# A change to a kernel

A Trainium2 kernel in raw Bass. Each change is traced through the code before it is run; then its result is given, and at the end why.

## The inputs

The reference program's inputs, by name, type and shape:

~~~text
x: float32 [64, 128, 512]
cond_512: float32 [64, 256]
L0_cond_k_aff_w: float32 [512, 256]
L0_cond_k_aff_b: float32 [512]
L0_cond_k_w: float32 [512, 512]
L0_cond_k_b: float32 [512]
L0_cond_o_aff_w: float32 [512, 256]
L0_cond_o_aff_b: float32 [512]
L0_cond_o_w: float32 [512, 512]
L0_cond_o_b: float32 [512]
L1_cond_W_dec: float32 [256, 15390]
L1_cond_b_dec: float32 [15390]
L1_cond_V: float32 [30, 512]
~~~

## The kernel

This version passes the check below. Parts that the changes do not touch are left out, as marked.

~~~python
import concourse.bass as bass
from concourse import mybir
from contextlib import ExitStack
def cond_resid_kernel(
    nc: bass.Bass,
    x: bass.AP,
    cond: bass.AP,
    k_aff_w: bass.AP,
    k_aff_b: bass.AP,
    k_w: bass.AP,
    k_b: bass.AP,
    o_aff_w: bass.AP,
    o_aff_b: bass.AP,
    o_w: bass.AP,
    o_b: bass.AP,
    W_dec: bass.AP,
    b_dec: bass.AP,
    V: bass.AP,
    out: bass.AP,
):
    f32 = mybir.dt.float32
    f32r = mybir.dt.float32r
    bf16 = mybir.dt.bfloat16
    ALU = mybir.AluOpType
    ACT = mybir.ActivationFunctionType
    AX = mybir.AxisListType
    B, N, F = x.shape
    S = cond.shape[1]
    K = V.shape[0]
    H = 16
    D = F // H
    P = 128
    Q = 4
    T = B // Q
    KT = F // P
    ST = S // P
    TOK = Q * N
    GG = N // 8
    E = 2 * H
    DQ = 2
    KP = 32
    SCALE = float(D) ** -0.5
    EPS = 1e-8
    BIG = 1e30
    COLS = H * N
    SK, DK, SO, DO = range(4)
    NPAR = 4 * KT * Q
    ctx = ExitStack()
    with ctx:
        def sb(name, shape, dt=f32):
            return ctx.enter_context(nc.sbuf_tensor(name, shape, dt))
        def sem(name):
            return ctx.enter_context(nc.semaphore(name))
        arena = sb("arena", [P, 8192 + 6 * 2048 + 2048 + 3 * 2048])
        at = [0]
        def cut(n):
            at[0] += n
            return arena[:, at[0] - n:at[0]]
        blockdiag = cut(8192)
        x1t = cut(2048)
        aq = cut(2048)
        an = cut(2048)
        pr = cut(2048)
        vt = cut(2048)
        yb = cut(2048)
        xtok = cut(2048)
        xtb = cut(6144)
        bd = blockdiag.rearrange("p (c m) -> p c m", c=Q)
        bd_scores = blockdiag.rearrange("p (q c e g) -> p q c e g", q=Q, c=4, e=E)
        bd_probs = blockdiag.rearrange("p (c g q e) -> p c g q e", c=Q, g=GG, q=Q)
        kn_v = x1t.rearrange("p (m q n) -> p m q n", m=KT, q=Q)
        kq_v = aq.rearrange("p (e c g) -> p e c g", e=E, c=4)
        kq_s = aq.rearrange("p (m k n) -> p m k n", m=KT, k=4)
        v_v = vt.rearrange("p (g q d) -> p g q d", g=GG, q=Q)
        aq_v = aq.rearrange("p (e c g) -> p e c g", e=E, c=4)
        aq_s = aq.rearrange("p (m k n) -> p m k n", m=KT, k=4)
        an_v = an.rearrange("p (m q n) -> p m q n", m=KT, q=Q)
        x1_v = x1t.rearrange("p (m q n) -> p m q n", m=KT, q=Q)
        yb_v = yb.rearrange("p (q f) -> p q f", q=Q)
        xtok_v = xtok.rearrange("p (q f) -> p q f", q=Q)
        xtb_v = xtb.rearrange("p (s m q n) -> p s m q n", s=3, m=KT, q=Q)
        hi = sb("hi", [P, KT, TOK], f32r)
        lo = sb("lo", [P, KT, TOK], f32r)
        w_hi = [sb(f"w_hi{n}", [P, KT, F], f32r) for n in range(2)]
        w_lo = [sb(f"w_lo{n}", [P, KT, F], f32r) for n in range(2)]
        md = sb("md", [P, GG * Q, 32], f32r)
        rmax = sb("rmax", [P, GG * Q])
        par = sb("par", [P, T, NPAR])
        pst = sb("pst", [P, 3, NPAR])
        ubias = sb("ubias", [P, T])
        ub_st = sb("ub_st", [P, 3])
# ... lines 92 to 95 left out
        v_lo = sb("v_lo", [P, Q, F], f32r)
        kp = sb("kp", [P, 4, E, GG])
        ident = sb("ident", [P, P])
        eye32 = sb("eye32", [P, 32])
        ones_bd = sb("ones_bd", [P, P])
        neg_bd = sb("neg_bd", [P, P], f32r)
        mask_l = sb("mask_l", [2, P], bf16)
        mask_r = sb("mask_r", [2, TOK], bf16)
        aff_b = sb("aff_b", [P, 2, KT])
# ... lines 105 to 119 left out
        CI = 8
        CH = P // CI
        CC = CI * K
        NC = 4
        wc = [arena[:, 12288 + 4 * CC * n:12288 + 4 * CC * (n + 1)].rearrange("p (m h c) -> p m h c", m=ST, h=2)
              for n in range(NC)]
        u_raw = xtb[:, 2048:2048 + P * K]
        us = [a.rearrange("p (t q k) -> p t q k", t=T, q=Q)
              for a in (vt, yb, an, pr)]
        u_dram = nc.dram_tensor("u_scratch", [T, P, KT, Q, KP], f32)
        Gp = ctx.enter_context(nc.psum_tensor("Gp", [P, 4, TOK], f32))
        Wp = ctx.enter_context(nc.psum_tensor("Wp", [P, 4, TOK], f32))
        def g_bank(j):
            return Gp[:, j, :]
        def w_bank(j):
            return Wp[:, j, :]
# ... lines 136 to 138 left out
        ld_wc = [sem(f"ld_wc{n}") for n in range(NC)]
        st_u = [sem("st_u0"), sem("st_u1")]
        made_ident, made_masks, padded = sem("made_ident"), sem("made_masks"), sem("padded")
        cst = sem("cst")
        cst_part = sem("cst_part")
        zeroed = sem("zeroed")
        pe_ct, act_ct = sem("pe_ct"), sem("act_ct")
        pe_aff, act_aff = sem("pe_aff"), sem("act_aff")
        pe_sty, dve_sty, act_sty = sem("pe_sty"), sem("dve_sty"), sem("act_sty")
        pe_w, act_whi, act_wsq, dve_wlo = sem("pe_w"), sem("act_whi"), sem("act_wsq"), sem("dve_wlo")
        pe_dem, dve_dem, pool_style = sem("pe_dem"), sem("dve_dem"), sem("pool_style")
        dve_sum, act_root, dve_newton = sem("dve_sum"), sem("act_root"), sem("dve_newton")
        act_ln, act_rec, dve_zlo = sem("act_ln"), sem("act_rec"), sem("dve_zlo")
        act_vhi, dve_vlo = sem("act_vhi"), sem("dve_vlo")
        pe_ul, act_ul = sem("pe_ul"), sem("act_ul")
        pe_u, act_u, pe_ut, dve_u, dve_pad, dve_clear = (
# ... lines 155 to 157 left out
        k0_moved = sem("k0_moved")
        k_moved, a_moved = sem("k_moved"), sem("a_moved")
        stored = [sem(f"stored{b}") for b in range(Q)]
        pe_t, pe_q, pe_s, pe_m, pe_d, pe_v, pe_pv, pe_o, pe_z, pe_y, pe_x = (
            sem(n) for n in ("pe_t", "pe_q", "pe_s", "pe_m", "pe_d", "pe_v", "pe_pv", "pe_o", "pe_z", "pe_y", "pe_x"))
        pe_hilo = sem("pe_hilo")
        act_hi, act_xtb, act_k, act_v, act_exp, act_aq, act_ahi, act_z, act_y, act_bp = (
            sem(n) for n in ("act_hi", "act_xtb", "act_k", "act_v", "act_exp", "act_aq", "act_ahi", "act_z", "act_y", "act_bp"))
        dve_lo, dve_max, dve_div, dve_bp, dve_bs, dve_alo, dve_x1, dve_out, dve_kp = (
            sem(n) for n in ("dve_lo", "dve_max", "dve_div", "dve_bp", "dve_bs", "dve_alo", "dve_x1", "dve_out", "dve_kp"))
        pool_md, pool_par, pool_ub = sem("pool_md"), sem("pool_par"), sem("pool_ub")
        def steps(eng, body):
            for t in (0, 1):
                body(t, t % 3, True, True, t >= 1)
            with eng.Fori(0, (T - 4) // 3) as triple:
                for n in range(2, 5):
                    body(3 * triple + n, n % 3, True, True, True)
            for t in (T - 2, T - 1, T):
                body(t, t % 3, t < T - 1, t < T, True)
        def later(t):
            return type(t) is not int or t >= 2
        block = ctx.enter_context(nc.Block())
        @block.sync
        def _(sp):
# ... lines 182 to 184 left out
            for w, a in enumerate((k_aff_b, o_aff_b)):
                sp.dma_start(aff_b[:, w, :], a.rearrange("(t p) -> p t", p=P),
                             allow_slow_non_contiguous=True).then_inc(ld_small, 16)
            for w, a in enumerate((k_w, o_w)):
                sp.dma_start(w_in[w], a.rearrange("(t p) i -> p t i", p=P)).then_inc(ld_w[w], 16)
            for w, a in enumerate((k_b, o_b)):
                sp.dma_start(bias[:, w, :], a.rearrange("(t p) -> p t", p=P),
                             allow_slow_non_contiguous=True).then_inc(ld_bias, 16)
            for n in range(2 * CH):
                pair, ch = n // CH, n % CH
# ... lines 195 to 209 left out
            def body(t, r, nxt, cur, prev):
                static = type(t) is int
                at_once = (lambda v: v) if static else sp.to_reg
                t_of_next, k_of_next = at_once(4 * (t + 2)), at_once(4 * (t + 2))
                aq_made, tiles_before = at_once(4 * (t + 1)), at_once(4 * t)
                a_moves, steps_before = at_once(256 * t), at_once(t)
                outs = [at_once(4 * (t - 1) + b + 1) for b in range(Q)]
                if nxt:
                    if not static or t < T - 2:
                        sp.wait_ge(pe_t, t_of_next)
                        sp.dma_start(xtok_v, x[bass.ds(Q * (t + 2), Q)].rearrange("q n f -> n q f")).then_inc(x_in, 16)
                    sp.wait_ge(act_k, k_of_next)
                    if prev:
                        sp.wait_ge(a_moved, a_moves)
                    for k in range(4):
                        for q in range(Q):
                            sp.dma_start(kq_s[D * q:D * (q + 1), :, k, :], kn_v[D * k:D * (k + 1), :, q, :])\
                              .then_inc(k_moved, 16)
                if cur:
                    sp.wait_ge(act_aq, aq_made)
                    if prev:
                        sp.wait_ge(act_ahi, tiles_before)
                        sp.wait_ge(dve_alo, tiles_before)
                    for k in range(4):
                        for q in range(Q):
                            sp.dma_start(an_v[D * k:D * (k + 1), :, q, :], aq_s[D * q:D * (q + 1), :, k, :])\
                              .then_inc(a_moved, 16)
                    if prev:
                        sp.wait_ge(pe_z, steps_before)
                    sp.dma_start(ust[:, :, :, :], u_dram[t]).then_inc(u_in, 16)
                if prev:
                    for b in range(Q):
                        sp.wait_ge(dve_out, outs[b])
                        sp.dma_start(out[Q * (t - 1) + b], yb_v[:, b, :]).then_inc(stored[b], 16)
# ... lines 244 to 247 left out
        def _(pool):
            pool.memset(ident[:, :], 0.0).then_inc(cst_part, 1)
            pool.wait_ge(cst_part, 1)
            pool.affine_select(out=ident[:, :], in_=ident[:, :], compare_op=ALU.not_equal, fill=1.0, base=0,
                               pattern=[[-1, P]], channel_multiplier=1).then_inc(made_ident, 1)
# ... lines 253 to 269 left out
            pool.tensor_copy(pst[:, 0, KT * Q:2 * KT * Q], par[:, 0, KT * Q:2 * KT * Q]).then_inc(pool_style, 1)
            pool.wait_ge(dve_dem, 2)
            pool.tensor_copy(pst[:, 0, 2 * KT * Q:NPAR], par[:, 0, 2 * KT * Q:NPAR]).then_inc(pool_par, 1)
            pool.memset(ones_bd[:, :], 0.0).then_inc(cst_part, 1)
            pool.memset(neg_bd[:, :].bitcast(f32), 0.0).then_inc(cst_part, 1)
            pool.memset(mask_l[:, :], 0.0).then_inc(cst_part, 1)
            pool.memset(mask_r[:, :], -BIG).then_inc(cst_part, 1)
            pool.wait_ge(cst_part, 5)
            for m, fill in ((mask_l, 1.0), (mask_r, 0.0)):
                v = m[:, :].rearrange("k (a e) -> k a e", e=2)
                pool.affine_select(out=v, in_=v, compare_op=ALU.not_equal, fill=fill, base=0,
                                   pattern=[[0, v.shape[1]], [-1, 2]], channel_multiplier=1).then_inc(made_masks, 1)
            for q in range(Q):
                r = slice(32 * q, 32 * (q + 1))
                pool.memset(ones_bd[r, r], 1.0).then_inc(cst, 1)
                pool.memset(neg_bd[r, r].bitcast(f32), -1.0).then_inc(cst, 1)
                pool.tensor_copy(eye32[r, :], ident[r, r]).then_inc(cst, 1)
            pool.wait_ge(cst, 12)
            pool.wait_ge(act_k, 4)
            for k in range(4):
                for q in range(Q):
                    pool.dma_start(kq_s[D * q:D * (q + 1), :, k, :], kn_v[D * k:D * (k + 1), :, q, :])\
                        .then_inc(k0_moved, 16)
            pool.wait_ge(act_ul, 1)
            def body(t, r, nxt, cur, prev):
                if nxt:
                    if later(t):
                        pool.wait_ge(dve_x1, 4 * (t - 1))
                    pool.tensor_copy(pst[:, (r + 1) % 3, :],
                                     par[:, bass.ds(t + 1, 1), :].rearrange("p a n -> p (a n)")).then_inc(pool_par, 1)
                if cur:
                    if later(t):
                        pool.wait_ge(dve_zlo, t - 1)
                    pool.tensor_copy(ub_st[:, r:r + 1], ubias[:, bass.ds(t, 1)]).then_inc(pool_ub, 1)
                    for j in range(4):
                        pool.wait_ge(dve_max, 4 * t + j + 1)
                        if prev:
                            pool.wait_ge(pe_m, 4 * (t - 1) + j + 1)
                        c = slice(16 * j, 16 * (j + 1))
                        pool.tensor_tensor(md[:, c, :], rmax[:, c].unsqueeze(2).to_broadcast([P, 16, 32]),
                                           eye32[:, :].unsqueeze(1).to_broadcast([P, 16, 32]), ALU.mult)\
                            .then_inc(pool_md, 1)
            steps(pool, body)
        @block.tensor
        def _(pe):
# ... lines 315 to 334 left out
            def u_chunk(n):
                pe.wait_ge(ld_wc[n % NC], 32 * (n // NC + 1))
                if n >= 2:
                    pe.wait_ge(act_u, n - 1)
                for m in range(ST):
                    for h in range(2):
                        last = pe.matmul(w_bank(2 + n % 2)[B * h:B * (h + 1), 0:CC], ct[:, m, :], wc[n % NC][:, m, h, :],
                                         start=(m == 0), stop=(m == ST - 1))
                last.then_inc(pe_u, 1)
            def transpose_u(pair):
                pe.wait_ge(act_u, CH * (pair + 1))
                for n in range(8):
                    if pair or n >= 4:
                        pe.wait_ge(dve_u, 2 * (8 * pair + n - 3))
                    else:
                        pe.wait_ge(act_k, n + 1)
                    for k in range(4 * n, min(4 * n + 4, K)):
                        last = pe.transpose(g_bank(n % 4)[:, (k % 4) * P:(k % 4 + 1) * P],
                                            u_raw.rearrange("p (i k) -> p i k", k=K)[:, :, k], ident[:, :])
                    last.then_inc(pe_ut, 1)
            def demodulation(w, o):
                if o == 0:
                    pe.wait_ge(act_wsq, 4 * (w + 1))
                    pe.wait_ge(dve_sty, 2)
                for i in range(KT):
                    last = pe.matmul(w_bank(w)[:, o * B:(o + 1) * B], w_sq[w][:, i, o * P:(o + 1) * P],
                                     sty2[:, w, i, :], start=(i == 0), stop=(i == KT - 1))
                if o == KT - 1:
                    last.then_inc(pe_dem, 1)
# ... lines 364 to 403 left out
            for m in range(KT):
                def bank_free(m):
                    pe.wait_ge(dve_lo, m + 1)
                def part_ready(i):
                    if m == 0:
                        pe.wait_ge(act_hi, i + 1)
                        pe.wait_ge(dve_lo, i + 1)
                project(0, (m,), g_bank, pe_q, bank_free, part_ready, pe_hilo if m == 3 else None)
            for n in range(12, CH):
# ... lines 413 to 423 left out
                u_chunk(n)
            transpose_u(1)
            pe.wait_ge(made_masks, 2)
            pe.wait_ge(cst, 12)
            def body(t, r, nxt, cur, prev):
                def second_layer_left(bank):
                    pe.wait_ge(act_y, 4 * (t - 2) + bank + 1)
                if nxt:
                    pe.wait_ge(x_in, 16 * (t + 2))
                    for i in range(KT):
# ... lines 434 to 440 left out
                        for q in range(Q):
                            last = pe.transpose(w_bank(i)[:, q * N:(q + 1) * N], xtok_v[:, q, i * P:(i + 1) * P],
                                                ident[:, :])
                        last.then_inc(pe_t, 1)
                if cur:
                    pe.wait_ge(dve_kp, t + 1)
                    pe.wait_ge(dve_bs, t + 1)
                    for j in range(4):
                        if later(t):
                            pe.wait_ge(dve_out, 4 * (t - 2) + j + 1)
                        elif prev:
                            pe.wait_ge(act_aq, 4 * (t - 1) + j + 1)
# ... lines 453 to 456 left out
                        for g in range(4 * j, 4 * j + 4):
                            for c in range(4):
                                last = pe.matmul(g_bank(j)[32 * c:32 * (c + 1), (g % 4) * P:(g % 4 + 1) * P],
                                                 kp[:, c, :, g], bd_scores[:, :, c, :, g],
                                                 start=False, stop=False, skip_group_check=True)
                        last.then_inc(pe_s, 1)
                    for j in range(4):
                        if nxt:
                            pe.wait_ge(act_xtb, 4 * (t + 1) + j + 1)
                            pe.wait_ge(dve_lo, 4 * (t + 1) + j + 1)
                        else:
                            second_layer_left(j)
                        for g in range(4 * j, 4 * j + 4):
                            last = pe.transpose(w_bank(j)[:, (g % 4) * P:(g % 4 + 1) * P],
                                                kp[:, :, :, g].rearrange("p c e -> p (c e)"), ident[:, :])
                        last.then_inc(pe_v, 1)
                def k_projection(*tiles):
                    def bank_free(m):
                        pe.wait_ge(act_v, 4 * t + m + 1)
                    def part_ready(i):
                        if 0 in tiles:
                            pe.wait_ge(act_hi, 4 * (t + 1) + i + 1)
                            pe.wait_ge(dve_lo, 4 * (t + 1) + i + 1)
                    project(0, tiles, w_bank, pe_q, bank_free, part_ready, pe_hilo if 3 in tiles else None)
                if nxt:
                    k_projection(0)
                    k_projection(1)
                if cur:
                    for j in range(4):
                        pe.wait_ge(pool_md, 4 * t + j + 1)
                        pe.matmul(g_bank(j), neg_bd[:, :], md[:, 16 * j:16 * (j + 1), :].rearrange("p a e -> p (a e)"),
                                  start=False, stop=True, skip_group_check=True).then_inc(pe_m, 1)
                if nxt:
                    k_projection(2)
                    k_projection(3)
                if cur:
                    for j in range(4):
                        pe.wait_ge(act_exp, 4 * t + j + 1)
                        pe.matmul(g_bank(j), ones_bd[:, :], pr[:, 512 * j:512 * (j + 1)], start=True, stop=True)\
                            .then_inc(pe_d, 1)
                if prev:
                    def bank_free(m):
                        if nxt:
                            pe.wait_ge(act_k, 4 * (t + 1) + m + 1)
                        elif cur:
                            pe.wait_ge(act_v, 4 * t + m + 1)
                        else:
                            second_layer_left(m)
                    def part_ready(i):
                        pe.wait_ge(act_ahi, 4 * (t - 1) + i + 1)
                        pe.wait_ge(dve_alo, 4 * (t - 1) + i + 1)
                    for tiles in ((0, 1), (2,), (3,)):
                        project(1, tiles, w_bank, pe_o, bank_free, part_ready)
                if cur:
                    pe.wait_ge(act_v, 4 * (t + 1))
                    for j in range(4):
                        if j % 2 == 0:
                            pe.wait_ge(dve_bp, 2 * t + j // 2 + 1)
                            pe.wait_ge(act_bp, 2 * t + j // 2 + 1)
                        for g in range(4 * j, 4 * j + 4):
                            for q in range(Q):
                                last = pe.matmul(g_bank(j)[32 * q:32 * (q + 1), (g % 4) * P:(g % 4 + 1) * P],
                                                 v_v[:, g, q, :], bd_probs[:, :, g, q, :], start=True, stop=True)
                        last.then_inc(pe_pv, 1)
                if prev:
                    pe.wait_ge(dve_x1, 4 * t)
# ... lines 523 to 543 left out
        def _(act):
# ... lines 545 to 557 left out
            def raw_u(n):
                ch = n % CH
                act.wait_ge(pe_u, n + 1)
                if n == CH:
                    act.wait_ge(pe_ut, 8)
                act.activation(u_raw[:, ch * CC:(ch + 1) * CC], w_bank(2 + n % 2)[:, 0:CC], ACT.Copy)\
                    .then_inc(act_u, 1)
# ... lines 565 to 611 left out
            for n in range(CH, 2 * CH):
                raw_u(n)
            def factor(r, kind, i, q):
                n = (kind * KT + i) * Q + q
                return pst[:, r, n:n + 1]
            def body(t, r, nxt, cur, prev):
                if nxt:
                    act.wait_ge(pool_par, t + 2)
                    if later(t):
                        act.wait_ge(pe_o, 4 * (t - 1))
                        act.wait_ge(dve_x1, 4 * (t - 1))
                    else:
                        act.wait_ge(pe_q, 4 * (t + 1))
                    for i in range(KT):
                        act.wait_ge(pe_t, 4 * (t + 1) + i + 1)
                        for q in range(Q):
                            last = act.activation(hi[:, i, q * N:(q + 1) * N], w_bank(i)[:, q * N:(q + 1) * N],
# ... lines 629 to 632 left out
                if cur:
                    if prev:
                        act.wait_ge(pe_pv, 4 * t)
                    else:
                        for pair in range(2):
                            act.wait_ge(st_u[pair], 32)
                    for j in range(4):
                        act.wait_ge(pe_v, 4 * t + j + 1)
                        act.activation(vt[:, 512 * j:512 * (j + 1)], w_bank(j), ACT.Copy).then_inc(act_v, 1)
                def k_out(m):
                    act.wait_ge(pe_q, 4 * (t + 1) + m + 1)
                    for q in range(Q):
                        last = act.activation(kn_v[:, m, q, :], w_bank(m)[:, q * N:(q + 1) * N], ACT.Identity,
                                              bias=bias[:, 0, m:m + 1], scale=factor((r + 1) % 3, DK, m, q))
                    last.then_inc(act_k, 1)
                if nxt:
                    if cur:
                        if prev:
                            act.wait_ge(k_moved, 256 * t)
                        else:
                            act.wait_ge(k0_moved, 256)
                    if later(t):
                        act.wait_ge(pe_x, 4 * (t - 1))
                    k_out(0)
                    k_out(1)
                if cur:
                    if prev:
                        act.wait_ge(dve_bp, 2 * t)
                        act.wait_ge(act_bp, 2 * t)
                    for j in range(4):
                        act.wait_ge(pe_m, 4 * t + j + 1)
                        act.activation(pr[:, 512 * j:512 * (j + 1)], g_bank(j), ACT.Exp, scale=SCALE)\
                            .then_inc(act_exp, 1)
                def attended_hi(i):
                    if i == 0:
                        act.wait_ge(a_moved, 256 * t)
                    if not nxt:
                        act.wait_ge(pe_o, 4 * (t - 1))
                    elif i < KT - 1:
                        act.wait_ge(pe_hilo, 3 * (t + 1) + i + 1)
                    for q in range(Q):
                        last = act.activation(hi[:, i, q * N:(q + 1) * N], an_v[:, i, q, :], ACT.Copy,
                                              scale=factor((r + 2) % 3, SO, i, q))
                    last.then_inc(act_ahi, 1)
                if nxt:
                    k_out(2)
                if prev:
                    attended_hi(0)
                if nxt:
                    k_out(3)
                if prev:
                    for i in range(1, KT):
                        attended_hi(i)
                if cur:
                    for h in range(2):
                        for j in (2 * h, 2 * h + 1):
                            act.wait_ge(pe_d, 4 * t + j + 1)
                            act.activation(g_bank(j), g_bank(j), ACT.Ln).then_inc(act_ln, 1)
                        for j in (2 * h, 2 * h + 1):
                            act.wait_ge(act_ln, 4 * t + j + 1)
                            act.activation(g_bank(j), g_bank(j), ACT.Exp, scale=-1.0).then_inc(act_rec, 1)
                    for h in range(2):
                        act.wait_ge(dve_div, 4 * t + 2 * h + 2)
                        c = slice(1024 * h, 1024 * (h + 1))
                        for q in range(DQ, Q):
                            p = slice(32 * q, 32 * (q + 1))
                            last = act.activation(bd[p, q, c], pr[p, c], ACT.Copy)
                        last.then_inc(act_bp, 1)
                    if nxt:
                        act.wait_ge(dve_kp, t + 2)
                    if prev:
                        act.wait_ge(a_moved, 256 * t)
                    for j in range(4):
                        act.wait_ge(pe_pv, 4 * t + j + 1)
                        act.activation(aq_v[:, :, :, 4 * j:4 * (j + 1)],
                                       g_bank(j).rearrange("p (g c e) -> p e c g", g=4, c=4), ACT.Copy)\
                            .then_inc(act_aq, 1)
                if prev:
                    act.wait_ge(pe_z, t)
                    act.wait_ge(pool_ub, t)
                    if later(t):
                        act.wait_ge(pe_y, 4 * (t - 1))
                    act.activation(z_hi[:, :], w_bank(0)[:, 0:N], ACT.Identity,
                                   bias=ub_st[:, (r + 2) % 3:(r + 2) % 3 + 1]).then_inc(act_z, 1)
                    for b in range(Q):
                        act.wait_ge(pe_y, 4 * (t - 1) + b + 1)
                        if later(t):
                            act.wait_ge(stored[b], 16 * (t - 1))
                        act.activation(yb_v[:, b, :], w_bank(b), ACT.Copy).then_inc(act_y, 1)
            steps(act, body)
        @block.vector
        def _(dve):
# ... lines 725 to 740 left out
            def add_eps(w):
                dve.wait_ge(pe_dem, w + 1)
                dve.tensor_scalar(dem[:, w, :], w_bank(w)[:, 0:KT * B], EPS, None, ALU.add).then_inc(dve_sum, 1)
# ... lines 744 to 759 left out
            def u_with_bias(pair):
                for n in range(8):
                    ks = min(4, K - 4 * n)
                    dve.wait_ge(pe_ut, 8 * pair + n + 1)
                    for h in range(2):
                        dve.tensor_tensor(us[2 * pair + h][:, :, :, 4 * n:4 * n + ks].rearrange("p t q k -> p (t q) k"),
                                          g_bank(n % 4)[:, 0:ks * P].rearrange("p (k h b) -> p h b k", h=2, b=B)[:, h],
                                          bdec[:, 2 * pair + h, 4 * n:4 * n + ks].unsqueeze(1).to_broadcast([P, B, ks]),
                                          ALU.add).then_inc(dve_u, 1)
# ... lines 769 to 795 left out
            for q in range(Q):
                p = slice(32 * q, 32 * (q + 1))
                last = dve.tensor_copy(bd[p, q, :], spare[p, :])
            last.then_inc(dve_bs, 1)
            dve.wait_ge(pe_u, 2 * CH)
            for n in range(2, 4):
                dve.memset(us[n][:, :, :, K:KP], 0.0).then_inc(dve_pad, 1)
            dve.wait_ge(dve_pad, 5)
            u_with_bias(1)
            def factor(r, kind, i, q):
                n = (kind * KT + i) * Q + q
                return pst[:, r, n:n + 1]
            def body(t, r, nxt, cur, prev):
                if nxt:
                    dve.wait_ge(pool_par, t + 2)
                    for i in range(KT):
                        dve.wait_ge(act_xtb, 4 * (t + 1) + i + 1)
                        for q in range(Q):
                            c = slice(q * N, (q + 1) * N)
                            last = dve.scalar_tensor_tensor(out=lo[:, i, c], in0=w_bank(i)[:, c],
                                                            scalar=factor((r + 1) % 3, SK, i, q),
                                                            in1=hi[:, i, c].bitcast(f32),
                                                            op0=ALU.mult, op1=ALU.subtract)
                        last.then_inc(dve_lo, 1)
                if cur:
                    if prev:
                        dve.wait_ge(pool_md, 4 * t)
                    for j in range(4):
                        dve.wait_ge(pe_s, 4 * t + j + 1)
                        dve.tensor_reduce(rmax[:, 16 * j:16 * (j + 1)],
                                          g_bank(j).rearrange("p (a e) -> p a e", e=32), axis=AX.X, op=ALU.max)\
                            .then_inc(dve_max, 1)
                if prev:
                    for i in range(KT):
                        dve.wait_ge(act_ahi, 4 * (t - 1) + i + 1)
                        for q in range(Q):
                            c = slice(q * N, (q + 1) * N)
                            last = dve.scalar_tensor_tensor(out=lo[:, i, c], in0=an_v[:, i, q, :],
                                                            scalar=factor((r + 2) % 3, SO, i, q),
                                                            in1=hi[:, i, c].bitcast(f32),
                                                            op0=ALU.mult, op1=ALU.subtract)
                        last.then_inc(dve_alo, 1)
                if cur:
                    for h in range(2):
                        for j in (2 * h, 2 * h + 1):
                            dve.wait_ge(act_rec, 4 * t + j + 1)
                            c = slice(512 * j, 512 * (j + 1))
                            dve.tensor_tensor(pr[:, c], pr[:, c], g_bank(j), ALU.mult).then_inc(dve_div, 1)
                        dve.wait_ge(dve_div, 4 * t + 2 * h + 2)
                        c = slice(1024 * h, 1024 * (h + 1))
                        for q in range(DQ):
                            p = slice(32 * q, 32 * (q + 1))
                            last = dve.tensor_copy(bd[p, q, c], pr[p, c])
                        last.then_inc(dve_bp, 1)
                if prev:
                    if not nxt:
                        dve.wait_ge(pe_x, 4 * (t - 1))
                    if nxt:
                        dve.wait_ge(k_moved, 256 * (t + 1))
                    for m in range(4):
                        dve.wait_ge(pe_o, 4 * (t - 1) + m + 1)
                        for q in range(Q):
                            last = dve.scalar_tensor_tensor(out=x1_v[:, m, q, :], in0=w_bank(m)[:, q * N:(q + 1) * N],
                                                            scalar=factor((r + 2) % 3, DO, m, q),
                                                            in1=xtb_v[:, (r + 2) % 3, m, q, :],
                                                            op0=ALU.mult, op1=ALU.add)
                        last.then_inc(dve_x1, 1)
                if nxt:
                    dve.wait_ge(k_moved, 256 * (t + 1))
                    dve.wait_ge(pe_v, 4 * (t + 1))
                    dve.tensor_copy(kp[:, :, :, :].rearrange("p c e g -> p e c g"), kq_v).then_inc(dve_kp, 1)
                if prev:
                    dve.wait_ge(act_z, t)
                    dve.scalar_tensor_tensor(out=z_lo[:, :], in0=w_bank(0)[:, 0:N],
                                             scalar=ub_st[:, (r + 2) % 3:(r + 2) % 3 + 1],
                                             in1=z_hi[:, :].bitcast(f32), op0=ALU.add, op1=ALU.subtract)\
                        .then_inc(dve_zlo, 1)
                if nxt:
                    dve.wait_ge(pe_pv, 4 * (t + 1))
                    dve.wait_ge(dve_kp, t + 2)
                    for q in range(Q):
                        p = slice(32 * q, 32 * (q + 1))
# ... lines 878 to 885 left out
_INS = ['x', 'cond_512', 'L0_cond_k_aff_w', 'L0_cond_k_aff_b', 'L0_cond_k_w', 'L0_cond_k_b', 'L0_cond_o_aff_w',
        'L0_cond_o_aff_b', 'L0_cond_o_w', 'L0_cond_o_b', 'L1_cond_W_dec', 'L1_cond_b_dec', 'L1_cond_V']
def kernel(**inputs):
# ... lines 889 to 894 left out
    for name in _INS:
        a = _np.ascontiguousarray(inputs[name])
        arrays[f"in_{name}_dram"] = a
        args.append(nc.dram_tensor(f"in_{name}_dram", a.shape, _mybir.dt.from_np(a.dtype), kind="ExternalInput").ap())
    shape = inputs['x'].shape
    args.append(nc.dram_tensor("out_0_dram", shape, _mybir.dt.float32, kind="ExternalOutput").ap())
# ... lines 901 to 904 left out
~~~

## The check

Each version is built for the chip and then run in the instruction-level simulator with its race detector on. The run must end, and the outputs must be finite and agree with the reference within bounds. A version can fail by a data race, a semaphore race, a deadlock, NaN or inf, wrong values, a read of memory that it has not written, or a refusal by the build. The simulator fills memory that was never written with NaN and refuses most reads of bytes that still belong to an earlier tile.

## Change 1, to the kernel above

~~~diff
--- before.py
+++ after.py
@@ -51,7 +51,7 @@
             return ctx.enter_context(nc.sbuf_tensor(name, shape, dt))
         def sem(name):
             return ctx.enter_context(nc.semaphore(name))
-        arena = sb("arena", [P, 8192 + 6 * 2048 + 2048 + 3 * 2048])
+        arena = sb("arena", [P, 8192 + 7 * 2048 + 2048 + 3 * 2048])
         at = [0]
         def cut(n):
             at[0] += n
@@ -64,17 +64,19 @@
         vt = cut(2048)
         yb = cut(2048)
         xtok = cut(2048)
+        kn = cut(2048)
         xtb = cut(6144)
         bd = blockdiag.rearrange("p (c m) -> p c m", c=Q)
         bd_scores = blockdiag.rearrange("p (q c e g) -> p q c e g", q=Q, c=4, e=E)
         bd_probs = blockdiag.rearrange("p (c g q e) -> p c g q e", c=Q, g=GG, q=Q)
-        kn_v = x1t.rearrange("p (m q n) -> p m q n", m=KT, q=Q)
+        kn_v = kn.rearrange("p (m q n) -> p m q n", m=KT, q=Q)
         kq_v = aq.rearrange("p (e c g) -> p e c g", e=E, c=4)
         kq_s = aq.rearrange("p (m k n) -> p m k n", m=KT, k=4)
         v_v = vt.rearrange("p (g q d) -> p g q d", g=GG, q=Q)
         aq_v = aq.rearrange("p (e c g) -> p e c g", e=E, c=4)
         aq_s = aq.rearrange("p (m k n) -> p m k n", m=KT, k=4)
         an_v = an.rearrange("p (m q n) -> p m q n", m=KT, q=Q)
+        turned = x1t
         x1_v = x1t.rearrange("p (m q n) -> p m q n", m=KT, q=Q)
         yb_v = yb.rearrange("p (q f) -> p q f", q=Q)
         xtok_v = xtok.rearrange("p (q f) -> p q f", q=Q)
@@ -83,8 +85,9 @@
         lo = sb("lo", [P, KT, TOK], f32r)
         w_hi = [sb(f"w_hi{n}", [P, KT, F], f32r) for n in range(2)]
         w_lo = [sb(f"w_lo{n}", [P, KT, F], f32r) for n in range(2)]
-        md = sb("md", [P, GG * Q, 32], f32r)
         rmax = sb("rmax", [P, GG * Q])
+        rsum = sb("rsum", [P, GG * Q])
+        rinv = sb("rinv", [P, GG * Q])
         par = sb("par", [P, T, NPAR])
         pst = sb("pst", [P, 3, NPAR])
         ubias = sb("ubias", [P, T])
@@ -96,9 +99,6 @@
         v_lo = sb("v_lo", [P, Q, F], f32r)
         kp = sb("kp", [P, 4, E, GG])
         ident = sb("ident", [P, P])
-        eye32 = sb("eye32", [P, 32])
-        ones_bd = sb("ones_bd", [P, P])
-        neg_bd = sb("neg_bd", [P, P], f32r)
         mask_l = sb("mask_l", [2, P], bf16)
         mask_r = sb("mask_r", [2, TOK], bf16)
         aff_b = sb("aff_b", [P, 2, KT])
@@ -125,7 +125,7 @@
               for n in range(NC)]
         u_raw = xtb[:, 2048:2048 + P * K]
         us = [a.rearrange("p (t q k) -> p t q k", t=T, q=Q)
-              for a in (vt, yb, an, pr)]
+              for a in (vt, yb, an, x1t)]
         u_dram = nc.dram_tensor("u_scratch", [T, P, KT, Q, KP], f32)
         Gp = ctx.enter_context(nc.psum_tensor("Gp", [P, 4, TOK], f32))
         Wp = ctx.enter_context(nc.psum_tensor("Wp", [P, 4, TOK], f32))
@@ -139,7 +139,6 @@
         ld_wc = [sem(f"ld_wc{n}") for n in range(NC)]
         st_u = [sem("st_u0"), sem("st_u1")]
         made_ident, made_masks, padded = sem("made_ident"), sem("made_masks"), sem("padded")
-        cst = sem("cst")
         cst_part = sem("cst_part")
         zeroed = sem("zeroed")
         pe_ct, act_ct = sem("pe_ct"), sem("act_ct")
@@ -148,7 +147,7 @@
         pe_w, act_whi, act_wsq, dve_wlo = sem("pe_w"), sem("act_whi"), sem("act_wsq"), sem("dve_wlo")
         pe_dem, dve_dem, pool_style = sem("pe_dem"), sem("dve_dem"), sem("pool_style")
         dve_sum, act_root, dve_newton = sem("dve_sum"), sem("act_root"), sem("dve_newton")
-        act_ln, act_rec, dve_zlo = sem("act_ln"), sem("act_rec"), sem("dve_zlo")
+        dve_zlo = sem("dve_zlo")
         act_vhi, dve_vlo = sem("act_vhi"), sem("dve_vlo")
         pe_ul, act_ul = sem("pe_ul"), sem("act_ul")
         pe_u, act_u, pe_ut, dve_u, dve_pad, dve_clear = (
@@ -158,14 +157,16 @@
         k0_moved = sem("k0_moved")
         k_moved, a_moved = sem("k_moved"), sem("a_moved")
         stored = [sem(f"stored{b}") for b in range(Q)]
-        pe_t, pe_q, pe_s, pe_m, pe_d, pe_v, pe_pv, pe_o, pe_z, pe_y, pe_x = (
-            sem(n) for n in ("pe_t", "pe_q", "pe_s", "pe_m", "pe_d", "pe_v", "pe_pv", "pe_o", "pe_z", "pe_y", "pe_x"))
+        pe_t, pe_q, pe_s, pe_v, pe_pv, pe_o, pe_z, pe_y, pe_x = (
+            sem(n) for n in ("pe_t", "pe_q", "pe_s", "pe_v", "pe_pv", "pe_o", "pe_z", "pe_y", "pe_x"))
         pe_hilo = sem("pe_hilo")
         act_hi, act_xtb, act_k, act_v, act_exp, act_aq, act_ahi, act_z, act_y, act_bp = (
             sem(n) for n in ("act_hi", "act_xtb", "act_k", "act_v", "act_exp", "act_aq", "act_ahi", "act_z", "act_y", "act_bp"))
-        dve_lo, dve_max, dve_div, dve_bp, dve_bs, dve_alo, dve_x1, dve_out, dve_kp = (
-            sem(n) for n in ("dve_lo", "dve_max", "dve_div", "dve_bp", "dve_bs", "dve_alo", "dve_x1", "dve_out", "dve_kp"))
-        pool_md, pool_par, pool_ub = sem("pool_md"), sem("pool_par"), sem("pool_ub")
+        dve_sub, dve_rsum, dve_inv, dve_prob, dve_turned = (
+            sem(n) for n in ("dve_sub", "dve_rsum", "dve_inv", "dve_prob", "dve_turned"))
+        dve_lo, dve_max, dve_bp, dve_bs, dve_alo, dve_x1, dve_out, dve_kp = (
+            sem(n) for n in ("dve_lo", "dve_max", "dve_bp", "dve_bs", "dve_alo", "dve_x1", "dve_out", "dve_kp"))
+        pool_par, pool_ub = sem("pool_par"), sem("pool_ub")
         def steps(eng, body):
             for t in (0, 1):
                 body(t, t % 3, True, True, t >= 1)
@@ -270,21 +271,13 @@
             pool.tensor_copy(pst[:, 0, KT * Q:2 * KT * Q], par[:, 0, KT * Q:2 * KT * Q]).then_inc(pool_style, 1)
             pool.wait_ge(dve_dem, 2)
             pool.tensor_copy(pst[:, 0, 2 * KT * Q:NPAR], par[:, 0, 2 * KT * Q:NPAR]).then_inc(pool_par, 1)
-            pool.memset(ones_bd[:, :], 0.0).then_inc(cst_part, 1)
-            pool.memset(neg_bd[:, :].bitcast(f32), 0.0).then_inc(cst_part, 1)
             pool.memset(mask_l[:, :], 0.0).then_inc(cst_part, 1)
             pool.memset(mask_r[:, :], -BIG).then_inc(cst_part, 1)
-            pool.wait_ge(cst_part, 5)
+            pool.wait_ge(cst_part, 3)
             for m, fill in ((mask_l, 1.0), (mask_r, 0.0)):
                 v = m[:, :].rearrange("k (a e) -> k a e", e=2)
                 pool.affine_select(out=v, in_=v, compare_op=ALU.not_equal, fill=fill, base=0,
                                    pattern=[[0, v.shape[1]], [-1, 2]], channel_multiplier=1).then_inc(made_masks, 1)
-            for q in range(Q):
-                r = slice(32 * q, 32 * (q + 1))
-                pool.memset(ones_bd[r, r], 1.0).then_inc(cst, 1)
-                pool.memset(neg_bd[r, r].bitcast(f32), -1.0).then_inc(cst, 1)
-                pool.tensor_copy(eye32[r, :], ident[r, r]).then_inc(cst, 1)
-            pool.wait_ge(cst, 12)
             pool.wait_ge(act_k, 4)
             for k in range(4):
                 for q in range(Q):
@@ -301,14 +294,6 @@
                     if later(t):
                         pool.wait_ge(dve_zlo, t - 1)
                     pool.tensor_copy(ub_st[:, r:r + 1], ubias[:, bass.ds(t, 1)]).then_inc(pool_ub, 1)
-                    for j in range(4):
-                        pool.wait_ge(dve_max, 4 * t + j + 1)
-                        if prev:
-                            pool.wait_ge(pe_m, 4 * (t - 1) + j + 1)
-                        c = slice(16 * j, 16 * (j + 1))
-                        pool.tensor_tensor(md[:, c, :], rmax[:, c].unsqueeze(2).to_broadcast([P, 16, 32]),
-                                           eye32[:, :].unsqueeze(1).to_broadcast([P, 16, 32]), ALU.mult)\
-                            .then_inc(pool_md, 1)
             steps(pool, body)
         @block.tensor
         def _(pe):
@@ -424,7 +409,6 @@
                 u_chunk(n)
             transpose_u(1)
             pe.wait_ge(made_masks, 2)
-            pe.wait_ge(cst, 12)
             def body(t, r, nxt, cur, prev):
                 def second_layer_left(bank):
                     pe.wait_ge(act_y, 4 * (t - 2) + bank + 1)
@@ -458,7 +442,7 @@
                             for c in range(4):
                                 last = pe.matmul(g_bank(j)[32 * c:32 * (c + 1), (g % 4) * P:(g % 4 + 1) * P],
                                                  kp[:, c, :, g], bd_scores[:, :, c, :, g],
-                                                 start=False, stop=False, skip_group_check=True)
+                                                 start=False, stop=True, skip_group_check=True)
                         last.then_inc(pe_s, 1)
                     for j in range(4):
                         if nxt:
@@ -481,19 +465,8 @@
                 if nxt:
                     k_projection(0)
                     k_projection(1)
-                if cur:
-                    for j in range(4):
-                        pe.wait_ge(pool_md, 4 * t + j + 1)
-                        pe.matmul(g_bank(j), neg_bd[:, :], md[:, 16 * j:16 * (j + 1), :].rearrange("p a e -> p (a e)"),
-                                  start=False, stop=True, skip_group_check=True).then_inc(pe_m, 1)
-                if nxt:
-                    k_projection(2)
-                    k_projection(3)
-                if cur:
-                    for j in range(4):
-                        pe.wait_ge(act_exp, 4 * t + j + 1)
-                        pe.matmul(g_bank(j), ones_bd[:, :], pr[:, 512 * j:512 * (j + 1)], start=True, stop=True)\
-                            .then_inc(pe_d, 1)
+                if nxt:
+                    k_projection(2, 3)
                 if prev:
                     def bank_free(m):
                         if nxt:
@@ -634,8 +607,7 @@
                     if prev:
                         act.wait_ge(pe_pv, 4 * t)
                     else:
-                        for pair in range(2):
-                            act.wait_ge(st_u[pair], 32)
+                        act.wait_ge(st_u[0], 32)
                     for j in range(4):
                         act.wait_ge(pe_v, 4 * t + j + 1)
                         act.activation(vt[:, 512 * j:512 * (j + 1)], w_bank(j), ACT.Copy).then_inc(act_v, 1)
@@ -646,23 +618,16 @@
                                               bias=bias[:, 0, m:m + 1], scale=factor((r + 1) % 3, DK, m, q))
                     last.then_inc(act_k, 1)
                 if nxt:
-                    if cur:
-                        if prev:
-                            act.wait_ge(k_moved, 256 * t)
-                        else:
-                            act.wait_ge(k0_moved, 256)
-                    if later(t):
-                        act.wait_ge(pe_x, 4 * (t - 1))
+                    if prev:
+                        act.wait_ge(k_moved, 256 * t)
+                    else:
+                        act.wait_ge(k0_moved, 256)
                     k_out(0)
-                    k_out(1)
-                if cur:
-                    if prev:
-                        act.wait_ge(dve_bp, 2 * t)
-                        act.wait_ge(act_bp, 2 * t)
-                    for j in range(4):
-                        act.wait_ge(pe_m, 4 * t + j + 1)
-                        act.activation(pr[:, 512 * j:512 * (j + 1)], g_bank(j), ACT.Exp, scale=SCALE)\
-                            .then_inc(act_exp, 1)
+                if cur:
+                    for h in range(2):
+                        act.wait_ge(dve_sub, 4 * t + 2 * h + 2)
+                        c = slice(1024 * h, 1024 * (h + 1))
+                        act.activation(pr[:, c], pr[:, c], ACT.Exp, scale=SCALE).then_inc(act_exp, 1)
                 def attended_hi(i):
                     if i == 0:
                         act.wait_ge(a_moved, 256 * t)
@@ -675,28 +640,22 @@
                                               scale=factor((r + 2) % 3, SO, i, q))
                     last.then_inc(act_ahi, 1)
                 if nxt:
+                    k_out(1)
+                for i in range(KT - 1):
+                    if prev:
+                        attended_hi(i)
+                if nxt:
                     k_out(2)
-                if prev:
-                    attended_hi(0)
-                if nxt:
                     k_out(3)
                 if prev:
-                    for i in range(1, KT):
-                        attended_hi(i)
+                    attended_hi(KT - 1)
                 if cur:
                     for h in range(2):
-                        for j in (2 * h, 2 * h + 1):
-                            act.wait_ge(pe_d, 4 * t + j + 1)
-                            act.activation(g_bank(j), g_bank(j), ACT.Ln).then_inc(act_ln, 1)
-                        for j in (2 * h, 2 * h + 1):
-                            act.wait_ge(act_ln, 4 * t + j + 1)
-                            act.activation(g_bank(j), g_bank(j), ACT.Exp, scale=-1.0).then_inc(act_rec, 1)
-                    for h in range(2):
-                        act.wait_ge(dve_div, 4 * t + 2 * h + 2)
+                        act.wait_ge(dve_turned, 2 * t + h + 1)
                         c = slice(1024 * h, 1024 * (h + 1))
                         for q in range(DQ, Q):
                             p = slice(32 * q, 32 * (q + 1))
-                            last = act.activation(bd[p, q, c], pr[p, c], ACT.Copy)
+                            last = act.activation(bd[p, q, c], turned[p, c], ACT.Copy)
                         last.then_inc(act_bp, 1)
                     if nxt:
                         act.wait_ge(dve_kp, t + 2)
@@ -818,40 +777,68 @@
                                                             op0=ALU.mult, op1=ALU.subtract)
                         last.then_inc(dve_lo, 1)
                 if cur:
-                    if prev:
-                        dve.wait_ge(pool_md, 4 * t)
                     for j in range(4):
                         dve.wait_ge(pe_s, 4 * t + j + 1)
                         dve.tensor_reduce(rmax[:, 16 * j:16 * (j + 1)],
                                           g_bank(j).rearrange("p (a e) -> p a e", e=32), axis=AX.X, op=ALU.max)\
                             .then_inc(dve_max, 1)
-                if prev:
-                    for i in range(KT):
-                        dve.wait_ge(act_ahi, 4 * (t - 1) + i + 1)
-                        for q in range(Q):
-                            c = slice(q * N, (q + 1) * N)
-                            last = dve.scalar_tensor_tensor(out=lo[:, i, c], in0=an_v[:, i, q, :],
-                                                            scalar=factor((r + 2) % 3, SO, i, q),
-                                                            in1=hi[:, i, c].bitcast(f32),
-                                                            op0=ALU.mult, op1=ALU.subtract)
-                        last.then_inc(dve_alo, 1)
-                if cur:
+                    for j in range(4):
+                        dve.wait_ge(dve_max, 4 * t + j + 1)
+                        c = slice(512 * j, 512 * (j + 1))
+                        dve.tensor_tensor(pr[:, c].rearrange("p (a e) -> p a e", e=32),
+                                          g_bank(j).rearrange("p (a e) -> p a e", e=32),
+                                          rmax[:, 16 * j:16 * (j + 1)].unsqueeze(2).to_broadcast([P, 16, 32]),
+                                          ALU.subtract).then_inc(dve_sub, 1)
                     for h in range(2):
-                        for j in (2 * h, 2 * h + 1):
-                            dve.wait_ge(act_rec, 4 * t + j + 1)
-                            c = slice(512 * j, 512 * (j + 1))
-                            dve.tensor_tensor(pr[:, c], pr[:, c], g_bank(j), ALU.mult).then_inc(dve_div, 1)
-                        dve.wait_ge(dve_div, 4 * t + 2 * h + 2)
+                        dve.wait_ge(act_exp, 2 * t + h + 1)
+                        dve.tensor_reduce(rsum[:, 32 * h:32 * (h + 1)],
+                                          pr[:, 1024 * h:1024 * (h + 1)].rearrange("p (a e) -> p a e", e=32),
+                                          axis=AX.X, op=ALU.add).then_inc(dve_rsum, 1)
+                    dve.wait_ge(dve_rsum, 2 * t + 2)
+                    dve.reciprocal(rinv[:, :], rsum[:, :]).then_inc(dve_inv, 1)
+                    dve.wait_ge(dve_inv, t + 1)
+                    for h in range(2):
+                        v = pr[:, 1024 * h:1024 * (h + 1)].rearrange("p (a e) -> p a e", e=32)
+                        dve.tensor_tensor(v, v, rinv[:, 32 * h:32 * (h + 1)].unsqueeze(2).to_broadcast([P, 32, 32]),
+                                          ALU.mult).then_inc(dve_prob, 1)
+                def attended_lo(i):
+                    dve.wait_ge(act_ahi, 4 * (t - 1) + i + 1)
+                    for q in range(Q):
+                        c = slice(q * N, (q + 1) * N)
+                        last = dve.scalar_tensor_tensor(out=lo[:, i, c], in0=an_v[:, i, q, :],
+                                                        scalar=factor((r + 2) % 3, SO, i, q),
+                                                        in1=hi[:, i, c].bitcast(f32),
+                                                        op0=ALU.mult, op1=ALU.subtract)
+                    last.then_inc(dve_alo, 1)
+                if prev:
+                    attended_lo(0)
+                    attended_lo(1)
+                if cur:
+                    if later(t):
+                        dve.wait_ge(pe_x, 4 * (t - 1))
+                    elif not prev:
+                        dve.wait_ge(st_u[1], 32)
+                    for h in range(2):
+                        dve.wait_ge(dve_prob, 2 * t + h + 1)
+                        c = slice(1024 * h, 1024 * (h + 1))
+                        dve.transpose(turned[:, c], pr[:, c]).then_inc(dve_turned, 1)
+                if prev:
+                    attended_lo(2)
+                    attended_lo(3)
+                if cur:
+                    for h in range(2):
+                        dve.wait_ge(dve_turned, 2 * t + h + 1)
                         c = slice(1024 * h, 1024 * (h + 1))
                         for q in range(DQ):
                             p = slice(32 * q, 32 * (q + 1))
-                            last = dve.tensor_copy(bd[p, q, c], pr[p, c])
+                            last = dve.tensor_copy(bd[p, q, c], turned[p, c])
                         last.then_inc(dve_bp, 1)
                 if prev:
                     if not nxt:
                         dve.wait_ge(pe_x, 4 * (t - 1))
-                    if nxt:
-                        dve.wait_ge(k_moved, 256 * (t + 1))
+                    if cur:
+                        dve.wait_ge(act_bp, 2 * (t + 1))
+                        dve.wait_ge(dve_bp, 2 * (t + 1))
                     for m in range(4):
                         dve.wait_ge(pe_o, 4 * (t - 1) + m + 1)
                         for q in range(Q):
~~~

### Trace

1. Hunks, in order.
- `arena` grows 2048 words; `kn` is cut before `xtb`; `kn_v` moves to `kn`; `turned = x1t`.
- `md`, `eye32`, `ones_bd`, `neg_bd` go; `rsum`, `rinv` come.
- `us[3]` moves from `pr` to `x1t`.
- Semaphores `cst`, `act_ln`, `act_rec`, `pe_m`, `pe_d`, `dve_div`, `pool_md` go; `dve_sub`, `dve_rsum`, `dve_inv`, `dve_prob`, `dve_turned` come.
- Pool: constants and `md` loop go; `cst_part` wait 5 to 3.
- PE: score matmuls `stop=True`; `pe_m`, `pe_d` blocks go; `k_projection(2, 3)`.
- ACT: `st_u[1]` and `pe_x` waits go; Exp in place on `pr`; new order of `k_out`/`attended_hi`; `bd` copies read `turned`.
- DVE: softmax on `pr`, `dve.transpose`, `attended_lo` split, new waits before `x1_v`.

2. Layout and constants. `x1t` 8192, `aq` 10240, `an` 12288, `pr` 14336, `vt` 16384, `yb` 18432, `xtok` 20480, `kn` 22528, `xtb` 24576 to 30720, which equals the arena size. `md` freed 8 KiB, the amount `arena` gains. `transpose_u` writes K ≥ 29, and K ≤ 32; with K = 32, CC = 256 and `wc` spans 12288 to 16384, below `kn`. `cst_part`: ident memset 1 plus two mask memsets gives 3. Prologue lines that use `an`, `pr`, `x1t` or `spare` are left out.

3. `us[3]` in `x1t`. It is first written after `dve.wait_ge(pe_u, 2 * CH)`. Its DMA reader raises `st_u[1]`; the first overwrite is the transpose at t=0, behind `dve.wait_ge(st_u[1], 32)`. `us[2]` is `an`, overwritten by the `a_moved` DMAs behind `act_aq` 4, after `pe_pv`, `dve_bp`, `dve_turned`, and so after `st_u[1]`. `vt` is `us[0]`, still behind `st_u[0]`. The `ust` load from `u_dram` follows the `act_aq` wait on SP too. Both stores are thus complete.

4. `kn`. `k_out(0)` waits `k0_moved` 256 at t=0 and `k_moved` 256·t later, the DMAs that read `kn_v`. At t=1, 256 is the batch of SP body 0. With `kn` apart from `x1t`, the dropped `pe_x` wait guards nothing.

5. `x1t` as `turned` and `x1_v`. Transpose(t) overwrites x1 written in DVE body t-1; it waits `pe_x` 4(t-1): t=2 gives 4, the first four increments, from PE body 1. Its `bd`-copy readers of t-1 are covered at t≥2 by the waits before `x1_v` in body t-1. At t=1 no such wait ran in body 0. ACT's copies of t=0 precede `act_aq`, `a_moved` 256, `act_ahi` 1, which `attended_lo(0)` waits for. DVE's copies precede `pe_pv` (waits `dve_bp` 2), which DVE waited for at the end of body 0. `x1_v` in body t waits `act_bp` and `dve_bp` 2(t+1), exactly this trip's counts. Other readers of x1 are in lines left out.

6. `pr`, `rmax`, `rsum`, `rinv`. Chain at t=0: `pe_s` 1..4, `dve_max` 1..4, `dve_sub` 2 and 4, `act_exp` 1 and 2, `dve_rsum` 2, `dve_inv` 1, `dve_prob` 1, 2, `dve_turned` 1, 2. Every read-after-write has a wait. Subtract(t+1) overwrites `pr` after DVE waited `dve_turned` 2t+2. `rmax`, `rsum`, `rinv` are rewritten after DVE waited on increments that follow their readers. The subtract has one PSUM input. The transpose is SBUF to SBUF, 128×1024, in 32×32 blocks; all operands start at partition 0.

7. PSUM G banks. The PV matmuls overwrite `g_bank(j)` after `dve_bp`, which follows `dve_sub` 4t+4 through `act_exp` 2t+2. ACT no longer touches G before `pe_pv`. W banks keep `bank_free` on `act_v` and `act_k`.

8. `lo` and `hi`. `attended_hi(i)` for i<3 waits `pe_hilo` 3(t+1)+i+1, raised in the projection containing tile 3. Does `k_projection(2, 3)` still raise three per trip? `project` is left out; the passing code calls it with `(0, 1)`, but never with two tiles and `pe_hilo`. The printed lines do not decide it. `attended_hi(3)` has no wait of its own; it follows `k_out(3)`, which waits `pe_q` 4(t+1)+4, the last projection, whichever order tiles increment in.

9. Deadlock? ACT order: `act_v`, `k_out(0)`, Exp, `k_out(1)`, hi 0..2, `k_out(2)`, `k_out(3)`, hi 3, `bd` copies. PE's projections need `act_v`, `act_hi`, `dve_lo`, all earlier. DVE's softmax needs `pe_s` and Exp only. DVE's `attended_lo(0,1)` needs ACT hi 0, 1, needing `pe_hilo` and `a_moved` 256t, both independent of later DVE work. ACT's copies wait `dve_turned`, raised before `attended_lo(2)`. PE's output projection waits `dve_alo`, then PV waits `dve_bp`, then DVE waits `pe_o`. `pe_x` 4(t-1) comes from the previous PE body. At t=T-1 `nxt` is off, at t=T only `prev` runs; no cycle appears.

10. Values. Scores S sit as partitions (c, e) from `kp`, columns (g, q·32+e') from `bd_scores`. The old code subtracted the row max placed on the diagonal, so column e' received the max of row e', and summed over partitions: valid as S is symmetric in each 32×32 block, queries being keys. It gave the matrix normalised over partitions. The new code normalises over the free axis and transposes each block, giving the same layout: partition (c, key), column (g, q, query). The reductions use 16 and 32 groups of 32, matching 512 and 1024 columns. `scale=SCALE` is still applied after the max subtraction; masked entries give exp of a large negative number, 0, and each row keeps its max, so `rsum` ≥ 1.

11. Removed blocks and their waits. The `md` loop's waits guarded `md` and `rmax` only; the DVE wait on `pool_md` goes with them. ACT's waits on `dve_bp`, `act_bp` 2t guarded `pr`, now covered by step 6. The `bd` copies overwrite the scores layout read by the score matmuls; `pe_s` 4t+4 precedes `dve_turned` through the chain of step 6. DVE's `k_moved` wait before `x1_v` guarded `kn_v` in `x1t`, now separate. `pool.wait_ge(cst, 12)` ordered nothing that remains.

12. One more neighbour: the Exp for h=0 on ACT runs on `pr[0:1024]` while DVE subtracts into `pr[1024:2048]`; the bytes are disjoint and in SBUF. `stop=True` on every score matmul with `skip_group_check=True` leaves accumulation onto the mask matmul unchanged, since the Trainium skill, "PSUM — Partial Sum Buffer", states that the last-matmul flag has no observable effect.

13. Forecast. No printed line gives a certain fault. The riskiest new access is `dve.transpose(turned[:, c], ...)` into `x1t`, closed by `dve.wait_ge(pe_x, 4 * (t - 1))` and `dve.wait_ge(st_u[1], 32)`. Open risks lie in unseen lines: prologue uses of `pr` or `x1t`, and `pe_hilo` in the two-tile projection. A pass is expected.

Verdict before the run: it passes the check (chance of passing: 66 in 100).

### Result

The version passed the check.

## Why change 1 passed

A near version failed with a data race:

~~~text
RaceCondition: Single-core race (core 0)
WRITE(arena) without proper synchronization with prior op READ(arena) which is DVE instruction #185, but this WRITE is only synchronized with DVE instructions through #184.
Prior Instruction I-5203 : DVE TensorCopy wait:S[dve_turned]>=3 out=[dt.float32@arena_set:[[30720, 32], [1, 1024]]] in=[dt.float32@arena_set+8192:[[30720, 32], [1, 1024]]] 
[cut]
~~~

From that version to this one:

~~~diff
--- before.py
+++ after.py
@@ -839,4 +839,5 @@
                     if cur:
                         dve.wait_ge(act_bp, 2 * (t + 1))
+                        dve.wait_ge(dve_bp, 2 * (t + 1))
                     for m in range(4):
                         dve.wait_ge(pe_o, 4 * (t - 1) + m + 1)
~~~

The weak place is `x1t`, which now serves as both `turned` and `x1_v`. In one trip DVE copies `bd[p, q, c]` out of `turned[p, c]` and then overwrites those bytes through `out=x1_v[:, m, q, :]`. `dve.wait_ge(dve_bp, 2 * (t + 1))` holds the write until both halves of this trip's copies have signalled.

The near version lacks only that line. The message names the prior access: I-5203, a DVE TensorCopy waiting on `dve_turned` >= 3 and reading `arena_set+8192`. That is `turned` at t=1, h=0 (2·1+0+1 = 3), and t=1 is the first trip that writes `x1_v`. The writer is cut from the message; it is likely the `x1_v` write. The remaining waits do not reach those copies: `act_bp` follows `dve_turned`, and `pe_o` follows `dve_alo`, both raised before them.

The deciding rule comes from the message: a write must be synchronized with an earlier read on the same engine; here it was only through #184 against #185. The Trainium skill, "VectorE: DVE Perf Modes", measures stale data for same-engine read-after-write; for write-after-read it does not say. Harm on the chip: not run.

Before the change these copies read `pr`, so no such pair existed.

The trace in hindsight. Step 5 decided it, naming the `act_bp` and `dve_bp` waits at 2(t+1) before `x1_v`. Step 13 ranked the transpose as riskiest; the near run points at the `x1_v` write.

Step 9 stops short in "DVE's softmax needs `pe_s` and Exp only", which is true of DVE's own waits: while `nxt` is on, Exp stands behind `k_out(0)` on ACT, so in turn it needs `pe_q` 4(t+1)+1 and `k_moved` 256·t (`k0_moved` 256 at t=0). No cycle follows. Step 8 is false for the last two trips in "`attended_hi(3)` has no wait of its own": with `nxt` off there is no `k_out(3)`, and each `attended_hi(i)` waits `pe_o` 4(t-1).

Left-out lines carried step 2 (prologue uses of the arena), step 5 (`pe_x` increments), step 8 (`project`) and step 12 (the mask matmul). The pass settles, in the simulator, the doubts on `pe_hilo` in `k_projection(2, 3)` and on prologue uses of `pr` and `x1t`.

To carry over. When a change gives one SBUF range a second name, list every reader under the new name before the next write under the old one. In raw Bass the race detector wants a wait or an explicit drain for readers on the writer's own engine too.
